# A change to a kernel

A Trainium2 kernel in raw Bass. Each change is traced through the code before it is run; then its result is given, and at the end why.

## The inputs

The reference program's inputs, by name, type and shape:

~~~text
dense_ctx: float32 [2048, 16]
ids: int32 [2048, 40]
tbl_0: float32 [1000, 32]
tbl_1: float32 [12500, 32]
tbl_2: float32 [1250, 32]
tbl_3: float32 [1250, 32]
tbl_4: float32 [12500, 32]
tbl_5: float32 [125000, 32]
tbl_6: float32 [125000, 32]
tbl_7: float32 [125000, 32]
tbl_8: float32 [12500, 32]
tbl_9: float32 [1250, 32]
tbl_10: float32 [1000, 32]
tbl_11: float32 [12500, 32]
tbl_12: float32 [12500, 32]
tbl_13: float32 [12500, 32]
tbl_14: float32 [125000, 32]
tbl_15: float32 [125000, 32]
tbl_16: float32 [1250, 32]
tbl_17: float32 [125000, 32]
tbl_18: float32 [12500, 32]
tbl_19: float32 [12500, 32]
tbl_20: float32 [12500, 32]
tbl_21: float32 [12500, 32]
tbl_22: float32 [1250, 32]
tbl_23: float32 [1250, 32]
tbl_24: float32 [1000, 32]
tbl_25: float32 [12500, 32]
tbl_26: float32 [12500, 32]
tbl_27: float32 [1250, 32]
tbl_28: float32 [1250, 32]
tbl_29: float32 [12500, 32]
tbl_30: float32 [1000, 32]
tbl_31: float32 [12500, 32]
tbl_32: float32 [12500, 32]
tbl_33: float32 [12500, 32]
tbl_34: float32 [1000, 32]
tbl_35: float32 [12500, 32]
tbl_36: float32 [1250, 32]
tbl_37: float32 [1250, 32]
tbl_38: float32 [1000, 32]
tbl_39: float32 [1000, 32]
W_top1: float32 [796, 512]
b_top1: float32 [512]
W_top2: float32 [512, 256]
b_top2: float32 [256]
W_top3: float32 [256, 1]
L0_rec_bilinear_matrices: float32 [780, 32, 32]
~~~

## The kernel

This version passes the check below. Parts that the changes do not touch are left out, as marked.

~~~python
import numpy as np
import concourse.bass as bass
import concourse.mybir as mybir
from contextlib import ExitStack
F32 = mybir.dt.float32
F16 = mybir.dt.float16
BF16 = mybir.dt.bfloat16
I32 = mybir.dt.int32
ALU = mybir.AluOpType
ACT = mybir.ActivationFunctionType
P = 128
FIELDS, DIM = 40, 32
BATCH, DENSE = 2048, 16
H1, H2 = 512, 256
CF = P // DIM
CHUNKS = FIELDS // CF
PAIRS = FIELDS * (FIELDS - 1) // 2
ROWS = [256, 512, 512, 512, 256]
OFF = [sum(ROWS[:o]) for o in range(len(ROWS))]
BLOCKS = len(ROWS)
NB = max(ROWS)
SUBS = NB // P
assert sum(ROWS) == BATCH
CHUNK_OF_STEP = [CHUNKS - 1 - c for c in range(CHUNKS)]
def units_of(a):
    twin = [(a, a)] if a % 2 == 0 else []
    across = [(a, J) for J in range(CHUNKS - 1, a, -1)]
    return across + twin if a else twin + across
UNITS = [u for a in CHUNK_OF_STEP for u in units_of(a)]
NU = len(UNITS)
FIRST_UNIT = {c: UNITS.index(units_of(a)[0]) for c, a in enumerate(CHUNK_OF_STEP) if units_of(a)}
UPT = 8
ZT = (NU + UPT - 1) // UPT
DENSE_SLOT = UPT - 1
assert NU % UPT < UPT and NU % UPT and DENSE == CF * CF
def slot_runs():
    runs = []
    for t in range(ZT):
        ks = range(t * UPT, min(NU, (t + 1) * UPT))
        for a in CHUNK_OF_STEP:
            js = [UNITS[k][1] for k in ks if UNITS[k][0] == a]
            first = min([k for k in ks if UNITS[k][0] == a], default=0) - t * UPT
            if a in js:
                runs.append((t, a, a, a, first))
                js.remove(a)
                first += 1
            if js:
                runs.append((t, a, min(js), max(js), first))
    return runs
RUNS = slot_runs()
SLOT = {(a, J): slot + J - lo for _, a, lo, hi, slot in RUNS for J in range(lo, hi + 1)}
assert len(SLOT) == NU
CYCLES, FIRST_CYCLE = [], []
for _o in range(BLOCKS):
    _k = 0
    FIRST_CYCLE.append(len(CYCLES))
    while _k < NU:
        _ks = [_k]
        while (len(_ks) * ROWS[_o] < NB and _ks[-1] + 1 < NU and (_ks[-1] + 1) % UPT
               and UNITS[_ks[-1] + 1][0] == UNITS[_k][0]):
            _ks.append(_ks[-1] + 1)
        CYCLES.append((_o, _ks))
        _k += len(_ks)
G = len(CYCLES)
FIRST_CYCLE.append(G)
CYCLE_OF = {(o, k): g for g, (o, ks) in enumerate(CYCLES) for k in ks}
def pair(i, j):
    return i * (FIELDS - 1) - i * (i - 1) // 2 + (j - i - 1)
W_WIDTH = [P * len(units_of(a)) for a in CHUNK_OF_STEP]
W_START = [sum(W_WIDTH[:c]) for c in range(CHUNKS)]
W_COLS = sum(W_WIDTH)
def w_col(a, J):
    return W_START[CHUNK_OF_STEP.index(a)] + P * (J - a - (a % 2))
def back_pairs(a):
    return [(CF - 1 - f, CF - 1 - g, pair(CF * (a + 1) + f, CF * (a + 1) + g))
            for f in range(CF) for g in range(f + 1, CF)]
W_LOADS = [0 if a == CHUNKS - 1 else CF + (len(back_pairs(a)) if a % 2 == 0 else 0) for a in CHUNK_OF_STEP]
W1_LOADS = []
for _t, _a, _lo, _hi, _slot in RUNS:
    for _i in range(CF * _a, CF * _a + CF):
        _j = max(CF * _lo, _i + 1)
        if _j < CF * _hi + CF:
            W1_LOADS.append((_t, DIM * (_i - CF * _a) + CF * _slot + _j - CF * _lo, pair(_i, _j), CF * _hi + CF - _j))
    if _lo == _a:
        for _r, _q, _p in back_pairs(_a):
            W1_LOADS.append((_t, DIM * _r + CF * _slot + _q, _p, 1))
for _r in range(CF):
# ... lines 88 to 100 stand in the diff
MISC_AT = {g: [] for g in range(-1, G)}
def depth(job):
    return KC if job[0] == "look" else MLP_DEPTH[job[2]]
def place(jobs, first, last):
    weight = {job: 3 * NB if job[0] == "look" else 4 * ROWS[job[1]] for job in jobs}
    total = sum(weight[job] * depth(job) for job in jobs)
    done = 0
    for job in jobs:
        JOBS.append(job)
        for i in range(depth(job)):
            MISC_AT[first + done * (last - first) // total].append(job + (i,))
# ... lines 112 to 136 stand in the diff
FIRST_TURN = [min(n for n, t in enumerate(TURNS) if t[0] == o) for o in range(BLOCKS)]
TWINS = [(o, a) for o in range(BLOCKS) for a in CHUNK_OF_STEP if a % 2 == 0]
TWIN_CYCLE = [CYCLE_OF[(o, UNITS.index((a, a)))] for o, a in TWINS]
TWIN_AT = {g: [] for g in range(-2, G)}
MIX_AT = {g: [] for g in range(-2, G)}
def turn_cycle(o, J):
    return next((g for g in TURN_AT if (o, CHUNK_OF_STEP.index(J)) in TURN_AT[g]), -2)
for _n, (_o, _a) in enumerate(TWINS):
# ... lines 145 to 150 stand in the diff
    if 0 <= _g + 1 < G:
# ... lines 152 to 163 stand in the diff
            return ctx.enter_context(nc.sbuf_tensor(name, shape, dt))
        def ps(name, shape):
            return ctx.enter_context(nc.psum_tensor(name, shape, F32))
        def sem(name):
            return ctx.enter_context(nc.semaphore(name))
        NL = len(LOOKED)
# ... lines 170 to 183 stand in the diff
        z = sb("z", [P, Z_SLOTS, NB])
        W1 = sb("W1", [P, ZT, H1])
        W2 = sb("W2", [P, H1 // P, H2])
        W3 = sb("W3", [P, H2 // P])
        b1 = sb("b1", [P, H1 // P])
# ... lines 189 to 203 stand in the diff
        select = sb("select", [P, 2 * DIM - CF])
        idx_rows = nc.dram_tensor("idx_rows", (NL, BATCH), F16).ap()
        U = ps("U", [P, 2 * U_SLOTS, NB])
        bank_z = ps("bank_z", [P, NB])
# ... lines 208 to 213 stand in the diff
        hi_split, rest_made, mid_split, mid_rest_made, low_split = (
            sem("hi_split"), sem("rest_made"), sem("mid_split"), sem("mid_rest_made"), sem("low_split"))
# ... lines 216 to 227 stand in the diff
        z_kept, z_read = sem("z_kept"), sem("z_read")
        mlp_full, misc_kept = sem("mlp_full"), sem("misc_kept")
        y_stored = sem("y_stored")
# ... lines 231 to 241 stand in the diff
            o, i = divmod(n, len(RINGED))
            return 2 * (CYCLE_OF[(o, UNITS.index((0, RINGED[i])))] + 1)
# ... lines 244 to 250 stand in the diff
            sp.dma_start(idx[:, 0:ROWS[0] // P, :], tiles[:, 0:ROWS[0] // P, :]).then_inc(ids_loaded, 16)
            def load_W(c):
                a = CHUNK_OF_STEP[c]
                for r in range(CF):
                    i = CF * a + r
                    first = i + 1 if a % 2 == 0 else CF * a + CF
                    at = w_col(a, a) + (r + 1) * DIM if a % 2 == 0 else w_col(a, a + 1)
                    if first < FIELDS:
                        sp.dma_start(W[r * DIM:(r + 1) * DIM, at:W_START[c] + W_WIDTH[c]
                                       ].rearrange("d (j e) -> d j e", e=DIM),
                                     bil[pair(i, first):pair(i, FIELDS - 1) + 1].rearrange("j d e -> d j e")
                                     ).then_inc(W_landed[c], 16)
                for r, q, p in back_pairs(a) if a % 2 == 0 else []:
# ... lines 264 to 274 stand in the diff
                for t in range(ROWS[o] // P):
                    sp.dma_start(dense[:, t, :, CF * DENSE_SLOT:],
                                 dense_ctx[OFF[o] + t * P:OFF[o] + t * P + P, :].rearrange("p (r s) -> p r s", s=CF)
                                 ).then_inc(dense_loaded, 16)
            def store_y(o):
                sp.wait_ge(misc_kept, JOB[("mlp", o, RESULTS - 1)] + 1)
                sp.dma_start(out[OFF[o]:OFF[o] + ROWS[o], :].rearrange("n o -> o n"), y[0:1, 0:ROWS[o]]
                             ).then_inc(y_stored, 16)
            load_tab(sp, 0, 36)
            load_tab(sp, 0, 37)
            sp.wait_ge(stage_zeroed, 1)
            load_tab(sp, 0, 38)
            load_tab(sp, 0, 39)
# ... lines 288 to 294 stand in the diff
            load_wide(1, 0)
# ... lines 296 to 321 stand in the diff
        @block.gpsimd
        def _(pool):
            nc.gpsimd.memset(ident[:], 0.0).then_inc(ident_made, 1)
            nc.gpsimd.iota(row_of_i[:], pattern=[[1, KC]], base=0, channel_multiplier=KC).then_inc(row_of_made, 1)
            pool.wait_ge(ident_made, 1)
# ... lines 327 to 340 stand in the diff
                                ap=idx[:, OFF[o] // P + t, field:field + 1], axis=0),
                        ).then_inc(gathered[n % R_SLOTS], 16)
        @block.scalar
# ... lines 344 to 357 stand in the diff
                act.wait_ge(summed, CYCLE_OF[(o, min(NU, t * UPT + UPT) - 1)] + 1)
                at = o * ZT + t
                if at >= Z_SLOTS:
                    earlier, part = divmod(at - Z_SLOTS, ZT)
                    if part < ZT - 1:
                        act.wait_ge(z_read, earlier * (ZT - 1) + part + 1)
                    else:
                        act.wait_ge(mlp_full, earlier * RESULTS + H1 // P)
                nc.scalar.activation(z[:, at % Z_SLOTS, 0:ROWS[o]], bank_z[:, 0:ROWS[o]], ACT.Copy
                                     ).then_inc(z_kept, 1)
            def keep_turn(o, c):
# ... lines 369 to 394 stand in the diff
                    act.wait_ge(multiplied, 2 * (TWIN_CYCLE[n - 1] + 1))
                wait_kept(o, a + 1)
                for r in range(CF):
                    nc.scalar.activation(x_twin[r * DIM:(r + 1) * DIM, 1, 0:N],
                                         x_of(o, a + 1)[(CF - 1 - r) * DIM:(CF - r) * DIM, :], ACT.Copy)
                for r in range(2):
                    nc.scalar.activation(x_twin[r * DIM:(r + 1) * DIM, 0, 0:N],
                                         x_of(o, a + 1)[(CF - 1 - r) * DIM:(CF - r) * DIM, :], ACT.Copy)
            def mix_twin(n):
                (o, a), N = TWINS[n], ROWS[TWINS[n][0]]
                wait_kept(o, a)
                nc.scalar.activation(x_twin[2 * DIM:, 0, 0:N], x_of(o, a)[2 * DIM:, :], ACT.Copy
                                     ).then_inc(twin_copied, 1)
            def keep_mlp(o, j, bank):
                N = ROWS[o]
                act.wait_ge(mlp_full, o * RESULTS + j + 1)
                if j < H1 // P:
                    done = nc.scalar.activation(h1[:, j, 0:N], bank[:, 0:N], ACT.Relu, bias=b1[:, j:j + 1])
                elif j < RESULTS - 1:
                    m = j - H1 // P
                    done = nc.scalar.activation(h2[:, m, 0:N], bank[:, 0:N], ACT.Relu, bias=b2[:, m:m + 1])
                else:
                    if o:
                        act.wait_ge(y_stored, o * 16)
                    done = nc.scalar.activation(y[0:1, 0:N], bank[0:1, 0:N], ACT.Copy)
                done.then_inc(misc_kept, 1)
            act.wait_ge(wide_full, 1)
            nc.scalar.activation(idx_wide[0][:, :, 0:ROWS[0]].rearrange("p (b s) n -> p b s n", s=2),
                                 U[0:KP, 4:6, :].rearrange("p b (s n) -> p b s n", s=2), ACT.Copy
                                 ).then_inc(wide_made, 1)
            split_hi(0)
            split_mid(0)
            act.wait_ge(idx_T_full, 1)
            nc.scalar.activation(idx_T, U[0:NL, 0:BATCH // NB, :].rearrange("p b n -> p (b n)"), ACT.Copy
                                 ).then_inc(idx_T_made, 1)
            act.wait_ge(idx_T_made, 1)
            act.dma_start(idx_rows[:, :], idx_T).then_inc(idx_stored, 16)
            keep_look(0, 0)
            split_hi(1)
            nc.scalar.activation(dense[:].rearrange("p t r d -> p t (r d)"),
                                 ident[:].unsqueeze(1).to_broadcast([P, SUBS, P]), ACT.Copy, scale=0.0)
            nc.scalar.activation(W1[:].rearrange("p t n -> p (t n)").rearrange("p (b n) -> p b n", n=P),
# ... lines 437 to 444 stand in the diff
                        keep_z(o, ks[-1] // UPT)
                if g == G:
                    break
                for kind, o, j, i in MISC_AT.get(g, []):
                    if i == JOB_PARTS[(kind, o, j)] - 1:
                        if kind == "look":
                            keep_look(o, j)
                        else:
                            keep_mlp(o, j, misc)
# ... lines 454 to 459 left out
            for j in range(RESULTS):
                keep_mlp(BLOCKS - 1, j, misc if j == 0 else U[:, j - 1, :])
        @block.vector
        def _(dve):
            nc.vector.memset(stage[0][3 * DIM:, 2:4, :], 0.0)
            nc.vector.memset(stage[1][3 * DIM:, 0:1, :], 0.0).then_inc(stage_zeroed, 1)
            dve.wait_ge(ident_made, 2)
# ... lines 467 to 504 stand in the diff
                N = ROWS[o]
                at = 2 * (U_USE[("half", g, h)] % U_SLOTS)
                to = prod[:, (2 * g + h) % P_SLOTS]
                if 2 * g + h >= P_SLOTS:
                    dve.wait_ge(summed, (2 * g + h - P_SLOTS) // 2 + 1)
                dve.wait_ge(U_made, 2 * g + h + 1)
                Js = [UNITS[k][1] for k in ks]
                m = 0
                while m < len(ks):
                    n = 1
                    if UNITS[ks[m]][0] == Js[m]:
                        if h == 0:
                            nc.vector.tensor_tensor(to[:, 0, m * N:(m + 1) * N], U[:, at, m * N:(m + 1) * N],
                                                    x_of(o, Js[m]), ALU.mult)
                            last = nc.vector.tensor_tensor(to[:, 1, m * N:(m + 1) * N],
                                                           U[:, at + 1, m * N:(m + 1) * N],
                                                           x_twin[:, 0, 0:N], ALU.mult)
                        else:
                            last = nc.vector.tensor_tensor(to[:, :, m * N:(m + 1) * N],
                                                           U[:, at:at + 2, m * N:(m + 1) * N],
                                                           x_twin[:, :, 0:N], ALU.mult)
                    else:
                        while (m + n < len(ks) and UNITS[ks[m + n]][0] != Js[m + n]
                               and Js[m] in RINGED and Js[m + n] in RINGED
# ... lines 529 to 532 left out
                        else:
                            xs = x_of(o, Js[m]).unsqueeze(1)
                        last = nc.vector.tensor_tensor(
                            to[:, :, m * N:(m + n) * N].rearrange("p r (m n) -> p r m n", m=n),
                            U[:, at:at + 2, m * N:(m + n) * N].rearrange("p r (m n) -> p r m n", m=n),
                            xs.unsqueeze(1).to_broadcast([P, 2, n, N]), ALU.mult)
                    m += n
                last.then_inc(multiplied, 1)
            dve.wait_ge(row_of_f_made, 1)
            for k in range(ONES):
# ... lines 543 to 549 stand in the diff
            nc.vector.memset(select[:], 0.0).then_inc(select_zeroed, 1)
            dve.wait_ge(select_zeroed, 1)
            for s in range(CF):
                at = CF * (UPT - 1) + s
                last = nc.vector.memset(select[s * DIM:(s + 1) * DIM, at:at + 1], 1.0)
            last.then_inc(constants, 1)
            for g in range(-1, G):
# ... lines 557 to 582 stand in the diff
                                                start=(k == 0 and part == 0), stop=(k == KC - 1 and part == 2),
                                                skip_group_check=True)
                last.then_inc(ones_used, 1)
            def wait_U(user):
                n = U_USE[user]
                if n >= U_SLOTS:
                    prior = U_USERS[n - U_SLOTS]
                    if prior[0] == "half":
                        pe.wait_ge(multiplied, 2 * prior[1] + prior[2] + 1)
                    else:
                        pe.wait_ge(turn_kept, TURN[prior[1:]] + 1)
                return 2 * (n % U_SLOTS)
            def turn(o, c):
                n = TURN[(o, c)]
# ... lines 597 to 607 stand in the diff
                last.then_inc(turned, 1)
            def project(g):
                o, ks = CYCLES[g]
# ... lines 611 to 621 stand in the diff
                    if UNITS[k] == (a, a):
                        pe.wait_ge(twin_copied, TWINS.index((o, a)) + 1)
                for h in range(2):
                    at = wait_U(("half", g, h))
                    for m, k in enumerate(ks):
                        at_W = w_col(a, UNITS[k][1])
                        for r in (2 * h, 2 * h + 1):
                            row = slice(r * DIM, (r + 1) * DIM)
                            if UNITS[k] != (a, a):
                                last = nc.tensor.matmul(U[:, at + r % 2, m * N:(m + 1) * N], W[row, at_W:at_W + P],
                                                        x_of(o, a)[row, :], start=True, stop=True,
                                                        skip_group_check=True)
                                continue
                            for side in range(2):
                                own = side == 0 and r == 0 or side == 1 and r < CF - 1
                                x = x_of(o, a)[row, :] if own else x_twin[row, 1, 0:N]
                                last = nc.tensor.matmul(U[side * P // 2:(side + 1) * P // 2, at + r % 2,
                                                          m * N:(m + 1) * N],
                                                        W[row, at_W + side * P // 2:at_W + (side + 1) * P // 2], x,
                                                        start=True, stop=True, skip_group_check=True)
                    last.then_inc(U_made, 1)
            def sum_up(g):
                o, ks = CYCLES[g]
                N, t = ROWS[o], ks[0] // UPT
                if ks[0] % UPT == 0 and g:
                    pe.wait_ge(z_kept, o * ZT + t)
                pe.wait_ge(multiplied, 2 * g + 2)
                for m, k in enumerate(ks):
                    slot = SLOT[UNITS[k]]
                    sel = select[:, CF * (UPT - 1 - slot):CF * (UPT - 1 - slot) + DIM]
                    for r in range(CF):
                        last = nc.tensor.matmul(bank_z[r * DIM:(r + 1) * DIM, 0:N], sel,
                                                prod[:, (2 * g + r // 2) % P_SLOTS, r % 2, m * N:(m + 1) * N],
                                                start=(k == t * UPT), stop=(k % UPT == UPT - 1),
                                                skip_group_check=True)
                if ks[-1] == NU - 1:
                    pe.wait_ge(dense_loaded, 16 * sum(ROWS[:o + 1]) // P)
                    for h in range(N // P):
                        for r in range(CF):
                            last = nc.tensor.matmul(bank_z[r * DIM:(r + 1) * DIM, h * P:(h + 1) * P],
                                                    dense[:, h, r, :], ident[:], start=False, stop=True,
                                                    skip_group_check=True)
                last.then_inc(summed, 1)
            def mlp(o, j, t, bank):
                N, depth = ROWS[o], MLP_DEPTH[j]
                if o == 0 and j == 0 and t == 0:
                    pe.wait_ge(mlp_loaded, 16 * MLP_LOADS)
                if j == 0:
                    pe.wait_ge(z_kept, o * ZT + t + 1)
                for q in range(CF if j < RESULTS - 1 else 1):
                    if j < H1 // P:
                        lhs = W1[:, t, j * P + q * DIM:j * P + (q + 1) * DIM]
                        rhs = z[:, (o * ZT + t) % Z_SLOTS, 0:N]
                    elif j < RESULTS - 1:
                        m = j - H1 // P
                        lhs = W2[:, t, m * P + q * DIM:m * P + (q + 1) * DIM]
                        rhs = h1[:, t, 0:N]
                    else:
                        lhs, rhs = W3[:, t:t + 1], h2[:, t, 0:N]
                    res = bank[q * DIM:(q + 1) * DIM, 0:N] if j < RESULTS - 1 else bank[0:1, 0:N]
                    last = nc.tensor.matmul(res, lhs, rhs, start=(t == 0), stop=(t == depth - 1),
                                            skip_group_check=True)
                if t == depth - 1:
                    last.then_inc(mlp_full, 1)
                elif j == H1 // P - 1:
                    last.then_inc(z_read, 1)
            pe.wait_ge(ident_h_made, 1)
            pe.wait_ge(idx_h_made, 1)
            for s in range(CF):
                for t in range(ROWS[0] // P):
                    last = nc.tensor.matmul(U[0:KP, 4 + s // 2, (s % 2 * (ROWS[0] // P) + t) * P:][:, 0:P],
                                            idx_h[:, t, s:s + 1].to_broadcast([P, KP]), ident_h[:],
# ... lines 694 to 700 stand in the diff
            last.then_inc(idx_T_full, 1)
            for k in range(KC):
                look(0, 0, k)
            pe.wait_ge(constants, 1)
            pe.wait_ge(idx_T_made, 1)
            for g in range(-2, G):
                if 0 <= g + 1 < G:
# ... lines 708 to 710 left out
                for kind, o, j, i in MISC_AT.get(g, []):
                    if kind == "look":
                        look(o, j, i)
                    else:
                        if i == 0:
                            pe.wait_ge(misc_kept, JOB[(kind, o, j)])
                        mlp(o, j, i, misc)
                for o, c in TURN_AT[g]:
                    turn(o, c)
            o, n = BLOCKS - 1, JOB[("mlp", BLOCKS - 1, 0)]
            pe.wait_ge(misc_kept, n)
            for t in range(ZT - 1):
                mlp(o, 0, t, misc)
            sum_up(G - 1)
            for j in range(1, H1 // P):
                for t in range(ZT - 1):
                    mlp(o, j, t, U[:, j - 1, :])
            for j in range(H1 // P):
                mlp(o, j, ZT - 1, misc if j == 0 else U[:, j - 1, :])
            for t in range(H1 // P):
                pe.wait_ge(misc_kept, n + t + 1)
                for j in (4, 5):
                    mlp(o, j, t, U[:, j - 1, :])
            for t in range(H2 // P):
                pe.wait_ge(misc_kept, n + 4 + t + 1)
                mlp(o, 6, t, U[:, 5, :])
def kernel(**inputs):
# ... lines 738 to 741 left out
    for name, value in inputs.items():
# ... lines 743 to 745 left out
    out = nc.dram_tensor("out_y", (BATCH, 1), F32, kind="ExternalOutput").ap()
    dlrm_tower(nc, args["dense_ctx"], args["ids"], [args[f"tbl_{f}"] for f in range(FIELDS)], args["W_top1"],
# ... lines 748 to 750 left out
~~~

## The check

Each version is built for the chip and then run in the instruction-level simulator with its race detector on. The run must end, and the outputs must be finite and agree with the reference within bounds. A version can fail by a data race, a semaphore race, a deadlock, NaN or inf, wrong values, a read of memory that it has not written, or a refusal by the build. The simulator fills memory that was never written with NaN and refuses most reads of bytes that still belong to an earlier tile.

## Change 1, to the kernel above

~~~diff
--- before.py
+++ after.py
@@ -88,13 +88,28 @@
     W1_LOADS.append((ZT - 1, DIM * _r + CF * DENSE_SLOT, PAIRS + CF * _r, CF))
 MLP_LOADS = len(W1_LOADS) + 4
 KC, KP = 10, 125
-LOOKED = [36, 37, 38, 39, 0, 2, 3]
-GROUPS = [(9, [36, 37, 38, 39]), (0, [0, 2, 3])]
-VOCAB = {36: 1250, 37: 1250, 38: 1000, 39: 1000, 0: 1000, 2: 1250, 3: 1250}
-GATHERED = [[f for f in range(CF) if CF * a + f not in LOOKED] for a in CHUNK_OF_STEP]
-GROUP_OF_STEP = {CHUNK_OF_STEP.index(a): q for q, (a, _) in enumerate(GROUPS)}
-RINGED = [J for J in CHUNK_OF_STEP if J not in [a for a, _ in GROUPS]]
-LOOK_COL = {(o, J): sum(ROWS[:o]) * len(GROUPS) + ROWS[o] * q for o in range(BLOCKS) for q, (J, _) in enumerate(GROUPS)}
+GROUPS = [[36, 37, 38, 39], [0, 2, 3], [24, 9, 22, 23], [28, 30, 27]]
+LOOKED = [f for fs in GROUPS for f in fs]
+VOCAB = {36: 1250, 37: 1250, 38: 1000, 39: 1000, 0: 1000, 2: 1250, 3: 1250, 24: 1000, 9: 1250, 22: 1250, 23: 1250,
+         28: 1250, 30: 1000, 27: 1250}
+FIRST_LOOK = [0, 0, 1, 1]
+SPLIT_ORDER = [0, 1, 3, 2]
+SPLIT_AT = {1: 1, 3: 4, 2: 7}
+def looks_of(o, J):
+    return [q for q, fs in enumerate(GROUPS) if o >= FIRST_LOOK[q] and any(f // CF == J for f in fs)]
+def gathered_fields(o, a):
+    return [f for f in range(CF) if not any(CF * a + f in GROUPS[q] for q in looks_of(o, a))]
+GATHERED = {(o, c): gathered_fields(o, a) for o in range(BLOCKS) for c, a in enumerate(CHUNK_OF_STEP)}
+def pieces(fields):
+    found = []
+    for f in fields:
+        J, q = f // CF, f % CF
+        if found and found[-1][0] == J and found[-1][2] == q and found[-1][1] != 1:
+            found[-1] = (J, found[-1][1], q + 1)
+        else:
+            found.append((J, q, q + 1))
+    return found
+RINGED = CHUNK_OF_STEP[1:-1]
 MLP_DEPTH = [ZT] * (H1 // P) + [H1 // P] * (H2 // P) + [H2 // P]
 RESULTS = len(MLP_DEPTH)
 JOBS = [("look", 0, 0)]
@@ -112,25 +127,23 @@
             done += weight[job]
 def mlp_jobs(o, js=range(RESULTS)):
     return [("mlp", o, j) for j in js]
-place([("look", o, q) for o, q in ((1, 0), (0, 1), (2, 0), (1, 1), (3, 0))], 0, FIRST_CYCLE[1])
-place(mlp_jobs(0, (0, 1)) + [("look", 2, 1)] + mlp_jobs(0, (2, 3)) + [("look", 4, 0)] + mlp_jobs(0, (4, 5))
-      + [("look", 3, 1)] + mlp_jobs(0, (6,)) + [("look", 4, 1)], FIRST_CYCLE[1], FIRST_CYCLE[2] - 1)
-for _o in range(2, BLOCKS):
-    place(mlp_jobs(_o - 1), FIRST_CYCLE[_o], FIRST_CYCLE[_o + 1] - 1)
+place([("look", 1, 0), ("look", 0, 1), ("look", 1, 3), ("look", 1, 2)], 0, FIRST_CYCLE[1])
+for _o in range(1, BLOCKS):
+    _mlp, _next = mlp_jobs(_o - 1), _o + 1 < BLOCKS
+    place(_mlp[:2] + [("look", _o, 1)] + _mlp[2:4] + [("look", _o + 1, 0)] * _next + _mlp[4:]
+          + [("look", _o + 1, 3), ("look", _o + 1, 2)] * _next, FIRST_CYCLE[_o], FIRST_CYCLE[_o + 1] - 1)
 for _j in range(RESULTS):
     JOBS.append(("mlp", BLOCKS - 1, _j))
 JOB = {job: n for n, job in enumerate(JOBS)}
 JOB_PARTS = {job: depth(job) for job in JOBS}
 LOOK_ORDER = [job[1:] for job in JOBS if job[0] == "look"]
 LOOK_PART = {(o, q, k): n * KC + k for n, (o, q) in enumerate(LOOK_ORDER) for k in range(KC)}
-assert len(LOOK_ORDER) == len(GROUPS) * BLOCKS
-WIDE_ORDER = [[o for o, g in LOOK_ORDER if g == q] for q in range(len(GROUPS))]
-assert all(w == list(range(BLOCKS)) for w in WIDE_ORDER)
-TABS_SPLIT_AT = 1
+assert all(LOOK_ORDER.index((o, q)) >= 0 for q in range(len(GROUPS)) for o in range(FIRST_LOOK[q], BLOCKS))
+SPLIT = {q: n for n, q in enumerate(SPLIT_ORDER)}
 TURN_AT = {g: [] for g in range(-2, G)}
 for _o in range(BLOCKS):
     for _c in range(CHUNKS):
-        if GATHERED[_c]:
+        if GATHERED[(_o, _c)]:
             TURN_AT[max(-2, CYCLE_OF[(_o, FIRST_UNIT[_c])] - (3 if _o else 2))].append((_o, _c))
 TURNS = [t for g in range(-2, G) for t in TURN_AT[g]]
 TURN = {t: n for n, t in enumerate(TURNS)}
@@ -145,6 +158,7 @@
     _mix = max(turn_cycle(_o, _a), TWIN_CYCLE[_n] - 3)
     MIX_AT[_mix].append(_n)
     TWIN_AT[min(_mix, max(turn_cycle(_o, _a + 1), TWIN_CYCLE[_n - 1] + 1 if _n else -2))].append(_n)
+BURST, PAUSE = 8, 3
 U_SLOTS = 3
 U_USERS = []
 for _g in range(-2, G):
@@ -152,12 +166,12 @@
         U_USERS += [("half", _g + 1, 0), ("half", _g + 1, 1)]
     U_USERS += [("turn",) + t for t in TURN_AT[_g]]
 U_USE = {user: n for n, user in enumerate(U_USERS)}
-X_SLOTS, R_SLOTS, P_SLOTS, Z_SLOTS, ONES = 10, 12, 6, 10, 4
-assert all(sum(m[0] == "look" for m in ms) <= ONES // 2 for ms in MISC_AT.values())
+X_SLOTS, R_SLOTS, P_SLOTS, Z_SLOTS, ONES = 12, 7, 6, 10, 4
+assert all(sum(m[0] == "look" for m in ms) < ONES for ms in MISC_AT.values())
 def x_slot(o, J):
     return (o * len(RINGED) + RINGED.index(J)) % X_SLOTS
 def turned_with(slot, n):
-    return sum((ROWS[o] // P) * len(GATHERED[c]) for o, c in TURNS[:n + 1] if TURN[(o, c)] % R_SLOTS == slot)
+    return sum((ROWS[o] // P) * len(GATHERED[(o, c)]) for o, c in TURNS[:n + 1] if TURN[(o, c)] % R_SLOTS == slot)
 def dlrm_tower(nc, dense_ctx, ids, tables, W_top1, b_top1, W_top2, b_top2, W_top3, bil, out):
     with ExitStack() as ctx:
         def sb(name, shape, dt=F32):
@@ -170,14 +184,14 @@
         idx = sb("idx", [P, BATCH // P, FIELDS], I32)
         idx_h = sb("idx_h", [P, BATCH // P, NL], F16)
         ident_h = sb("ident_h", [P, P], F16)
-        idx_wide = [sb(f"idx_wide{q}", [KP, len(fs), NB], F16) for q, (_, fs) in enumerate(GROUPS)]
+        idx_wide = [sb(f"idx_wide{n}", [KP, CF, NB], F16) for n in range(2)]
         row_of = sb("row_of", [P, KC])
         row_of_i = sb("row_of_i", [P, KC], I32)
         tabs = sb("tabs", [P, NL, 3, KC * DIM], BF16)
         ones = sb("ones", [KP, ONES, CF, NB], BF16)
         rows = sb("rows", [P, R_SLOTS, SUBS, CF, DIM])
         x_T = sb("x_T", [P, X_SLOTS, NB])
-        x_look = sb("x_look", [P, BATCH * len(GROUPS)])
+        x_look = sb("x_look", [P, 3, NB])
         x_twin = sb("x_twin", [P, 2, NB])
         W = sb("W", [P, W_COLS])
         prod = sb("prod", [P, P_SLOTS, 2, NB])
@@ -189,15 +203,14 @@
         b2 = sb("b2", [P, H2 // P])
         h1 = sb("h1", [P, H1 // P, NB])
         h2 = sb("h2", [P, H2 // P, NB])
-        y = sb("y", [1, NB])
+        y = sb("y", [P, NB])
         prods = prod[:].rearrange("p s r n -> p (s r n)")
         spare_z = z[:, ZT:, :].rearrange("p s n -> p (s n)")
-        spare_h = h2[:].rearrange("p m n -> p (m n)")
-        T0, T1 = (len(fs) * KC * DIM for _, fs in GROUPS)
-        stage = [prods[:, 0:T0].rearrange("p (f n) -> p f n", n=KC * DIM),
-                 spare_z[:, 0:T1].rearrange("p (f n) -> p f n", n=KC * DIM)]
-        rest = [prods[:, T0:2 * T0].rearrange("p (f n) -> p f n", n=KC * DIM),
-                spare_h[:, 0:T1].rearrange("p (f n) -> p f n", n=KC * DIM)]
+        spare_h, spare_h1, spare_W = (t[:].rearrange("p m n -> p (m n)") for t in (h2, h1, W2))
+        TABS = [len(fs) * KC * DIM for fs in GROUPS]
+        stage = [prods[:, 0:TABS[0]], spare_z[:, 0:TABS[1]], spare_h1[:, 0:TABS[2]], spare_W[:, 0:TABS[3]]]
+        rest = [prods[:, TABS[0]:2 * TABS[0]], spare_h[:, 0:TABS[1]], spare_z[:, 0:TABS[2]], spare_h[:, 0:TABS[3]]]
+        stage, rest = ([t.rearrange("p (f n) -> p f n", n=KC * DIM) for t in ts] for ts in (stage, rest))
         idx_T = h1[:].rearrange("p m n -> p (m n)")[0:NL, :].bitcast(F16)[:, 0:BATCH]
         dense = sb("dense", [P, SUBS, CF, DIM])
         ident = sb("ident", [P, P])
@@ -208,6 +221,7 @@
         misc = ps("misc", [P, NB])
         ids_loaded, ids_rest_loaded = sem("ids_loaded"), sem("ids_rest_loaded")
         W_zeroed, stage_zeroed, W1_zeroed = sem("W_zeroed"), sem("stage_zeroed"), sem("W1_zeroed")
+        late_stage_zeroed = sem("late_stage_zeroed")
         select_zeroed, constants = sem("select_zeroed"), sem("constants")
         ident_made, row_of_made = sem("ident_made"), sem("row_of_made")
         tabs_landed = [sem(f"tabs_landed{q}") for q in range(len(GROUPS))]
@@ -216,12 +230,12 @@
         idx_h_made, idx_h_rest_made, idx_T_full, idx_T_made = sem("idx_h_made"), sem("idx_h_rest_made"), sem("idx_T_full"), sem("idx_T_made")
         ident_h_made, wide_full, wide_made = sem("ident_h_made"), sem("wide_full"), sem("wide_made")
         idx_stored = sem("idx_stored")
-        wide_landed = [sem(f"wide_landed{q}") for q in range(len(GROUPS))]
+        wide_landed = [sem(f"wide_landed{n}") for n in range(2)]
         row_of_f_made = sem("row_of_f_made")
         ones_made, ones_used = sem("ones_made"), sem("ones_used")
         gathered = [sem(f"gathered{s}") for s in range(R_SLOTS)]
         turned, turn_kept = sem("turned"), sem("turn_kept")
-        twin_copied = sem("twin_copied")
+        twin_copied, paused = sem("twin_copied"), sem("paused")
         W_landed = [sem(f"W_landed{c}") for c in range(CHUNKS)]
         mlp_loaded = sem("mlp_loaded")
         U_made, multiplied, summed = sem("U_made"), sem("multiplied"), sem("summed")
@@ -231,11 +245,11 @@
         dense_loaded = sem("dense_loaded")
         block = ctx.enter_context(nc.Block())
         def load_tab(queue, q, f):
-            queue.dma_start(stage[q][0:VOCAB[f] // KC, GROUPS[q][1].index(f), :],
+            queue.dma_start(stage[q][0:VOCAB[f] // KC, GROUPS[q].index(f), :],
                             tables[f].rearrange("(p k) d -> p (k d)", k=KC)).then_inc(tabs_landed[q], 16)
         def group_cols(q):
-            at = LOOKED.index(GROUPS[q][1][0])
-            return slice(at, at + len(GROUPS[q][1]))
+            at = LOOKED.index(GROUPS[q][0])
+            return slice(at, at + len(GROUPS[q]))
         def tab_cols(h):
             return slice(h * KC // 2 * DIM, (h + 1) * KC // 2 * DIM)
         def last_use(n):
@@ -244,7 +258,14 @@
         def x_of(o, J):
             if J in RINGED:
                 return x_T[:, x_slot(o, J), 0:ROWS[o]]
-            return x_look[:, LOOK_COL[(o, J)]:LOOK_COL[(o, J)] + ROWS[o]]
+            return x_look[:, o % 2 if J else 2, 0:ROWS[o]]
+        def free_of(o, J):
+            if J in RINGED:
+                n = o * len(RINGED) + RINGED.index(J) - X_SLOTS
+                return last_use(n) if n >= 0 else 0
+            if J == 0:
+                return 2 * FIRST_CYCLE[o]
+            return 2 * (CYCLE_OF[(o - 2, UNITS.index((0, J)))] + 1) if o > 1 else 0
         @block.sync
         def _(sp):
             tiles = ids.rearrange("(t p) f -> p t f", p=P)
@@ -264,11 +285,12 @@
                     at = w_col(a, a) + q * DIM
                     sp.dma_start(W[r * DIM:(r + 1) * DIM, at:at + DIM], bil[p]).then_inc(W_landed[c], 16)
             def load_wide(o, q):
-                if o:
-                    sp.wait_ge(ones_made, (LOOK_ORDER.index((o - 1, q)) + 1) * KC)
-                sp.dma_start(idx_wide[q][:, :, 0:ROWS[o]],
+                n = LOOK_ORDER.index((o, q))
+                if n > 1:
+                    sp.wait_ge(ones_made, (n - 1) * KC)
+                sp.dma_start(idx_wide[n % 2][:, 0:len(GROUPS[q]), 0:ROWS[o]],
                              idx_rows[group_cols(q), OFF[o]:OFF[o] + ROWS[o]].partition_broadcast(KP)
-                             ).then_inc(wide_landed[q], 16)
+                             ).then_inc(wide_landed[n % 2], 16)
             def load_dense(o):
                 if o:
                     sp.wait_ge(summed, FIRST_CYCLE[o])
@@ -288,7 +310,7 @@
             sp.dma_start(idx[:, ROWS[0] // P:, :], tiles[:, ROWS[0] // P:, :]).then_inc(ids_rest_loaded, 16)
             sp.wait_ge(W_zeroed, 1)
             load_W(1)
-            for f in GROUPS[1][1]:
+            for f in GROUPS[1]:
                 load_tab(sp, 1, f)
             load_W(2)
             sp.wait_ge(idx_stored, 16)
@@ -296,26 +318,32 @@
             load_wide(0, 1)
             load_W(3)
             load_W(4)
+            sp.wait_ge(late_stage_zeroed, 1)
+            for q in (3, 2):
+                for f in GROUPS[q]:
+                    load_tab(sp, q, f)
             sp.wait_ge(W1_zeroed, 1)
             load_dense(0)
-            load_wide(2, 0)
             for c in range(5, CHUNKS):
                 load_W(c)
-            load_wide(1, 1)
-            load_wide(3, 0)
-            for t, row, at, m in W1_LOADS:
+            load_wide(1, 3)
+            for t, row, at, m in W1_LOADS[:len(W1_LOADS) // 2]:
                 sp.dma_start(W1[row:row + m, t, :], W_top1[at:at + m, :]).then_inc(mlp_loaded, 16)
+            load_wide(1, 2)
+            for t, row, at, m in W1_LOADS[len(W1_LOADS) // 2:]:
+                sp.dma_start(W1[row:row + m, t, :], W_top1[at:at + m, :]).then_inc(mlp_loaded, 16)
+            sp.wait_ge(rest_made, 2 * SPLIT[3] + 2)
             sp.dma_start(W2[:], W_top2.rearrange("(m p) n -> p m n", p=P)).then_inc(mlp_loaded, 16)
             with nc.allow_non_contiguous_dma(reason="biases and output column, a few values"):
                 sp.dma_start(W3[:], W_top3.rearrange("(m p) o -> p (m o)", p=P)).then_inc(mlp_loaded, 16)
                 sp.dma_start(b1[:], b_top1.rearrange("(m p) -> p m", p=P)).then_inc(mlp_loaded, 16)
                 sp.dma_start(b2[:], b_top2.rearrange("(m p) -> p m", p=P)).then_inc(mlp_loaded, 16)
-            load_wide(2, 1)
-            load_wide(4, 0)
-            load_wide(3, 1)
-            load_wide(4, 1)
             for o in range(1, BLOCKS):
+                load_wide(o, 1)
                 load_dense(o)
+                if o + 1 < BLOCKS:
+                    for q in (0, 3, 2):
+                        load_wide(o + 1, q)
                 store_y(o - 1)
             store_y(BLOCKS - 1)
             sp.wait_ge(y_stored, 16 * BLOCKS)
@@ -327,14 +355,27 @@
             nc.gpsimd.affine_select(out=ident[:], in_=ident[:], compare_op=ALU.not_equal, fill=1.0, base=0,
                                     pattern=[[-1, P]], channel_multiplier=1).then_inc(ident_made, 1)
             pool.wait_ge(ids_loaded, 16)
+            pool.wait_ge(ident_made, 2)
+            begun = pauses = 0
             for n, (o, c) in enumerate(TURNS):
                 if n >= R_SLOTS:
                     pool.wait_ge(turned, n - R_SLOTS + 1)
-                for f in GATHERED[c]:
+                left = ROWS[o] // P * len(GATHERED[(o, c)]) - 1
+                for f in GATHERED[(o, c)]:
                     field = CF * CHUNK_OF_STEP[c] + f
-                    if n == FIRST_TURN[1] and f == GATHERED[c][0]:
+                    if n == FIRST_TURN[1] and f == GATHERED[(o, c)][0]:
                         pool.wait_ge(ids_rest_loaded, 16)
                     for t in range(ROWS[o] // P):
+                        if begun and begun % BURST == 0:
+                            pool.wait_ge(gathered[slot], landed)
+                            for _ in range(PAUSE):
+                                if pauses:
+                                    pool.wait_ge(paused, pauses)
+                                nc.gpsimd.memset(y[DIM:2 * DIM, :], 0.0).then_inc(paused, 1)
+                                pauses += 1
+                        begun += 1
+                        slot, landed = n % R_SLOTS, 16 * (turned_with(n % R_SLOTS, n) - left)
+                        left -= 1
                         nc.gpsimd.indirect_dma_start(
                             out=rows[:, n % R_SLOTS, t, f, :], out_offset=None, in_=tables[field][:, :],
                             in_offset=bass.IndirectOffsetOnAxis(
@@ -344,14 +385,14 @@
         def _(act):
             def split_hi(q):
                 fs = group_cols(q)
-                act.wait_ge(tabs_landed[q], 16 * len(GROUPS[q][1]))
+                act.wait_ge(tabs_landed[q], 16 * len(GROUPS[q]))
                 for h in range(2):
                     nc.scalar.activation(tabs[0:KP, fs, 0, tab_cols(h)], stage[q][0:KP, :, tab_cols(h)], ACT.Copy
                                          ).then_inc(hi_split, 1)
             def split_mid(q):
                 fs = group_cols(q)
                 for h in range(2):
-                    act.wait_ge(rest_made, 2 * q + h + 1)
+                    act.wait_ge(rest_made, 2 * SPLIT[q] + h + 1)
                     nc.scalar.activation(tabs[0:KP, fs, 1, tab_cols(h)], rest[q][0:KP, :, tab_cols(h)], ACT.Copy
                                          ).then_inc(mid_split, 1)
             def keep_z(o, t):
@@ -369,26 +410,27 @@
                 n, N = TURN[(o, c)], ROWS[o]
                 at = 2 * (U_USE[("turn", o, c)] % U_SLOTS)
                 J = CHUNK_OF_STEP[c]
-                if J in RINGED and o * len(RINGED) + RINGED.index(J) >= X_SLOTS:
-                    act.wait_ge(multiplied, last_use(o * len(RINGED) + RINGED.index(J) - X_SLOTS))
+                if free_of(o, J):
+                    act.wait_ge(multiplied, free_of(o, J))
                 act.wait_ge(turned, n + 1)
-                lo, hi = DIM * GATHERED[c][0], DIM * GATHERED[c][-1] + DIM
-                nc.scalar.activation(x_of(o, J)[lo:hi, :], U[lo:hi, at, 0:N], ACT.Copy).then_inc(turn_kept, 1)
+                for _, lo, hi in pieces([CF * J + f for f in GATHERED[(o, c)]]):
+                    last = nc.scalar.activation(x_of(o, J)[lo * DIM:hi * DIM, :], U[lo * DIM:hi * DIM, at, 0:N],
+                                                ACT.Copy)
+                last.then_inc(turn_kept, 1)
             def keep_look(o, q):
-                N, (J, fs) = ROWS[o], GROUPS[q]
                 act.wait_ge(ones_used, LOOK_PART[(o, q, KC - 1)] + 1)
-                if q == 1:
-                    nc.scalar.activation(x_of(o, J)[0:DIM, :], misc[0:DIM, 0:N], ACT.Copy)
-                    last = nc.scalar.activation(x_of(o, J)[2 * DIM:, :], misc[2 * DIM:, 0:N], ACT.Copy)
-                else:
-                    last = nc.scalar.activation(x_of(o, J), misc[:, 0:N], ACT.Copy)
+                for J, lo, hi in pieces(GROUPS[q]):
+                    if free_of(o, J):
+                        act.wait_ge(multiplied, free_of(o, J))
+                    last = nc.scalar.activation(x_of(o, J)[lo * DIM:hi * DIM, :], misc[lo * DIM:hi * DIM, 0:ROWS[o]],
+                                                ACT.Copy)
                 last.then_inc(misc_kept, 1)
             def wait_kept(o, J):
                 c = CHUNK_OF_STEP.index(J)
-                if GATHERED[c]:
+                if GATHERED[(o, c)]:
                     act.wait_ge(turn_kept, TURN[(o, c)] + 1)
-                if c in GROUP_OF_STEP:
-                    act.wait_ge(misc_kept, JOB[("look", o, GROUP_OF_STEP[c])] + 1)
+                for q in looks_of(o, J):
+                    act.wait_ge(misc_kept, JOB[("look", o, q)] + 1)
             def copy_twin(n):
                 (o, a), N = TWINS[n], ROWS[TWINS[n][0]]
                 if n:
@@ -437,8 +479,11 @@
                                  ident[:].unsqueeze(1).to_broadcast([P, ZT * H1 // P, P]), ACT.Copy, scale=0.0
                                  ).then_inc(W1_zeroed, 1)
             for g in range(-2, G + 1):
-                if g == TABS_SPLIT_AT + 1:
-                    split_mid(1)
+                for q, at in SPLIT_AT.items():
+                    if g == at - 1 and q > 1:
+                        split_hi(q)
+                    if g == at + 1:
+                        split_mid(q)
                 if g >= 1:
                     o, ks = CYCLES[g - 1]
                     if ks[-1] % UPT == UPT - 1 or ks[-1] == NU - 1:
@@ -467,38 +512,42 @@
             nc.vector.tensor_copy(ident_h[:], ident[:]).then_inc(ident_h_made, 1)
             dve.wait_ge(row_of_made, 1)
             nc.vector.tensor_copy(row_of[:], row_of_i[:]).then_inc(row_of_f_made, 1)
-            def to_half(t0, t1):
-                nc.vector.tensor_copy(idx_h[:, t0:t1, 0:4], idx[:, t0:t1, 36:40])
-                nc.vector.tensor_copy(idx_h[:, t0:t1, 4:5], idx[:, t0:t1, 0:1])
-                return nc.vector.tensor_copy(idx_h[:, t0:t1, 5:7], idx[:, t0:t1, 2:4])
+            beside = [(LOOKED.index(f), f, n) for f, n in ((36, 4), (0, 1), (2, 2), (24, 1), (9, 1), (22, 2), (28, 1),
+                                                           (30, 1), (27, 1))]
+            def to_half(t0, t1, runs):
+                for at, f, n in runs:
+                    last = nc.vector.tensor_copy(idx_h[:, t0:t1, at:at + n], idx[:, t0:t1, f:f + n])
+                return last
             dve.wait_ge(ids_loaded, 16)
-            to_half(0, ROWS[0] // P).then_inc(idx_h_made, 1)
+            to_half(0, ROWS[0] // P, beside[:1]).then_inc(idx_h_made, 1)
             for a in range(0, CHUNKS, 2):
                 zero = nc.vector.memset(W[:, w_col(a, a):w_col(a, a) + P], 0.0)
             zero.then_inc(W_zeroed, 1)
+            nc.vector.memset(stage[2][3 * DIM:, 0:1, :], 0.0)
+            nc.vector.memset(stage[3][3 * DIM:, 1:2, :], 0.0).then_inc(late_stage_zeroed, 1)
             def split_rest(q):
                 fs = group_cols(q)
                 for h in range(2):
-                    dve.wait_ge(hi_split, 2 * q + h + 1)
+                    dve.wait_ge(hi_split, 2 * SPLIT[q] + h + 1)
                     nc.vector.tensor_tensor(rest[q][0:KP, :, tab_cols(h)], stage[q][0:KP, :, tab_cols(h)],
                                             tabs[0:KP, fs, 0, tab_cols(h)], ALU.subtract).then_inc(rest_made, 1)
             def split_low(q):
                 fs = group_cols(q)
                 for h in range(2):
-                    dve.wait_ge(mid_split, 2 * q + h + 1)
+                    dve.wait_ge(mid_split, 2 * SPLIT[q] + h + 1)
                     nc.vector.tensor_tensor(tabs[0:KP, fs, 2, tab_cols(h)], rest[q][0:KP, :, tab_cols(h)],
                                             tabs[0:KP, fs, 1, tab_cols(h)], ALU.subtract).then_inc(low_split, 1)
             def one_hot(o, q, k):
-                N, fs = ROWS[o], GROUPS[q][1]
-                n = LOOK_PART[(o, q, k)]
+                N, fs = ROWS[o], GROUPS[q]
+                n, job = LOOK_PART[(o, q, k)], LOOK_ORDER.index((o, q))
                 if k == 0:
-                    if o == 0 and q == 0:
+                    if job == 0:
                         dve.wait_ge(wide_made, 1)
                     else:
-                        dve.wait_ge(wide_landed[q], 16 * (o + q))
+                        dve.wait_ge(wide_landed[job % 2], 16 * ((job + 1) // 2))
                 if n >= ONES:
                     dve.wait_ge(ones_used, n - ONES + 1)
-                nc.vector.tensor_scalar(ones[:, n % ONES, 0:len(fs), 0:N], idx_wide[q][:, :, 0:N],
+                nc.vector.tensor_scalar(ones[:, n % ONES, 0:len(fs), 0:N], idx_wide[job % 2][:, 0:len(fs), 0:N],
                                         row_of[0:KP, k:k + 1], None, ALU.is_equal).then_inc(ones_made, 1)
             def multiply(g, h):
                 o, ks = CYCLES[g]
@@ -543,7 +592,8 @@
                 one_hot(0, 0, k)
             split_rest(0)
             dve.wait_ge(ids_rest_loaded, 16)
-            to_half(ROWS[0] // P, BATCH // P).then_inc(idx_h_rest_made, 1)
+            to_half(ROWS[0] // P, BATCH // P, beside[:1])
+            to_half(0, BATCH // P, beside[1:]).then_inc(idx_h_rest_made, 1)
             split_low(0)
             for k in range(ONES, KC):
                 one_hot(0, 0, k)
@@ -557,26 +607,27 @@
                 if g >= 0:
                     multiply(g, 0)
                     multiply(g, 1)
-                if g == TABS_SPLIT_AT:
-                    split_rest(1)
-                if g == TABS_SPLIT_AT + 1:
-                    split_low(1)
+                for q, at in SPLIT_AT.items():
+                    if g == at:
+                        split_rest(q)
+                    if g == at + 1:
+                        split_low(q)
                 for kind, o, q, k in MISC_AT.get(g + 1, []):
                     if kind == "look":
                         one_hot(o, q, k)
         @block.tensor
         def _(pe):
             def look(o, q, k):
-                N, (J, fs) = ROWS[o], GROUPS[q]
+                N, fs = ROWS[o], GROUPS[q]
                 n, job = LOOK_PART[(o, q, k)], JOB[("look", o, q)]
                 if k == 0 and job:
                     pe.wait_ge(misc_kept, job)
-                if o == 0 and k % (KC // 2) == 0:
-                    pe.wait_ge(low_split, 2 * q + k // (KC // 2) + 1)
+                if o == FIRST_LOOK[q] and k % (KC // 2) == 0:
+                    pe.wait_ge(low_split, 2 * SPLIT[q] + k // (KC // 2) + 1)
                 pe.wait_ge(ones_made, n + 1)
                 for part in range(3):
                     for s, field in enumerate(fs):
-                        f = field - CF * J
+                        f = field % CF
                         last = nc.tensor.matmul(misc[f * DIM:(f + 1) * DIM, 0:N],
                                                 tabs[0:KP, LOOKED.index(field), part, k * DIM:(k + 1) * DIM],
                                                 ones[:, n % ONES, s, 0:N],
@@ -597,11 +648,11 @@
                 at = wait_U(("turn", o, c))
                 pe.wait_ge(gathered[n % R_SLOTS], 16 * turned_with(n % R_SLOTS, n))
                 for t in range(ROWS[o] // P):
-                    if len(GATHERED[c]) == CF:
+                    if len(GATHERED[(o, c)]) == CF:
                         last = nc.tensor.transpose(U[:, at, t * P:(t + 1) * P],
                                                    rows[:, n % R_SLOTS, t].rearrange("p f d -> p (f d)"), ident[:])
                     else:
-                        for f in GATHERED[c]:
+                        for f in GATHERED[(o, c)]:
                             last = nc.tensor.matmul(U[f * DIM:(f + 1) * DIM, at, t * P:(t + 1) * P],
                                                     rows[:, n % R_SLOTS, t, f, :], ident[:], start=True, stop=True,
                                                     skip_group_check=True)
@@ -611,11 +662,11 @@
                 N, a = ROWS[o], UNITS[ks[0]][0]
                 c = CHUNK_OF_STEP.index(a)
                 if ks[0] == FIRST_UNIT[c]:
-                    if GATHERED[c]:
+                    if GATHERED[(o, c)]:
                         pe.wait_ge(turn_kept, TURN[(o, c)] + 1)
-                    looked = 0 if c == 1 else c
-                    if looked in GROUP_OF_STEP:
-                        pe.wait_ge(misc_kept, JOB[("look", o, GROUP_OF_STEP[looked])] + 1)
+                    for J in [a, CHUNKS - 1] if c == 1 else [a]:
+                        for q in looks_of(o, J):
+                            pe.wait_ge(misc_kept, JOB[("look", o, q)] + 1)
                     if o == 0:
                         pe.wait_ge(W_landed[c], 16 * W_LOADS[c])
                 for k in ks:
@@ -694,7 +745,7 @@
                                             start=True, stop=True, skip_group_check=True)
             last.then_inc(wide_full, 1)
             for t in range(BATCH // P):
-                if t == ROWS[0] // P:
+                if t == 0:
                     pe.wait_ge(idx_h_rest_made, 1)
                 last = nc.tensor.matmul(U[0:NL, t // SUBS, t % SUBS * P:(t % SUBS + 1) * P], idx_h[:, t, :], ident_h[:],
                                         start=True, stop=True, skip_group_check=True)
~~~

### Trace

1. Hunks in order.
- Tables: four `GROUPS`, `FIRST_LOOK`, `SPLIT_ORDER`, per-block `GATHERED`, `pieces`.
- Placement of look and mlp jobs.
- `BURST`/`PAUSE`; `X_SLOTS` 12, `R_SLOTS` 7.
- Buffers: `idx_wide` as a ring of two, `x_look` with 3 slots, `y` on 128 partitions, `stage`/`rest` aliases in `h1`, `W2`, `h2`, `z`.
- Semaphores `late_stage_zeroed`, `paused`, `wide_landed[n]`.
- `free_of`, sync load order, Pool pauses, ACT pieces and splits, DVE `to_half`, splits and `one_hot`, PE look and project waits.

2. Space per partition. `tabs` +13440, `idx_h` +224, `idx_wide` +1024, `rows` -10240, `x_T` +4096, `x_look` -10240: net -1696. `y` keeps 2048 bytes. The visible buffers sum to about 210208 bytes against about 208 KiB, so this shrinks.

3. Job order. The looks are (0,0) (1,0) (0,1) (1,3) (1,2) (1,1) (2,0) (2,3) (2,2) (2,1) ... (4,1), numbers 0 to 17. `load_wide` n=2 waits `ones_made` 10 (job 0 consumed) and refills `idx_wide[0]`. n=3 waits 20, n=17 waits 160. `one_hot` waits `16*((job+1)//2)`: job 1 gives 16 on [1], job 2 gives 16 on [0], job 4 gives 32 on [0]. Could two DMAs be in flight on one `wide_landed`? Load n needs job n-2 consumed, which itself waited on load n-2. None overlap.

4. Does sync block in a cycle? `load_wide(0,1)` now waits 10 one-hots. Those need `low_split` of group 0, whose tables and ids are queued earlier, and nothing from `load_W(3)`. `load_wide(1,2)` waits 30, which needs looks (0,0), (1,0) and (0,1). `load_wide(2,0)` follows `load_dense(1)`, which waits `summed` 25, the end of block 0, while look (2,0) is spread over block 1. `load_wide(2,2)` waits 70, i.e. (2,0) done, before `store_y(0)`. No cycle.

5. Index columns. `beside` puts 36..39 at 0..3, then 0 at 4, 2 and 3 at 5, 24 at 7, 9 at 8, 22 and 23 at 9, then 28, 30, 27 at 11, 12, 13, matching `LOOKED`. The wide transposes need columns 0..3 of the first tiles. The full transposes read all 14, and `if t == 0` now waits `idx_h_rest_made`, raised after the last copy. DVE reaches that copy after `split_rest(0)`, which needs `split_hi(0)`, which comes after `wide_full`. No deadlock.

6. Aliases. `stage[2]` is 1280 floats of `h1`, where `idx_T` occupies partitions 0..13. The memset touches partitions 96 up; the table DMAs come after sync's `wait_ge(idx_stored, 16)`. `stage[3]` needs 960 of `W2`'s 1024 floats. Is `W2` loaded over it too soon? Sync waits `rest_made` 2*2+2=6, the end of `split_rest(3)`, itself behind `hi_split` 6. `rest[3]` reuses `rest[1]` in `h2`: DVE's `split_low(1)` waits `mid_split` 4, so ACT's reads are over before g=4. `rest[2]` reuses `stage[1]` in z slots 7..9, first kept by block 1. The zero rows match vocab 1000: 24 at index 0, 30 at index 1. Rows 100..124 are written.

7. Split counters. ACT runs `split_hi(3)` at g=3 (`hi_split` 5,6) and `split_hi(2)` at g=6 (7,8). DVE runs rests at 4 and 7, ACT mids at 5 and 8, DVE lows at 5 and 8. `SPLIT` gives 3→2, 2→3, so the waits agree. Look (1,3) starts at cycle 12 and (1,2) at 18, after both.

8. Partition windows. Groups give (6,0,1), (2,1,2), (5,2,4) and (7,0,1), (7,2,3), (6,3,4). Gathered [1,2,3] would give 1..2 and 2..4, since a piece starting at 1 never grows. PSUM quadrant `field % CF` is distinct within a group, and quadrant 1 of group 3 is never read. Each quadrant gets its own `start`, which the Trainium skill's PSUM page says clears bank by written quadrant.

9. x ring. (o,J) reuses n=8o+i-12. For (1,2) chunk 2: n=2, chunk 6 of block 0, last used at cycle 22, so `free_of` is 46. `keep_look(1,2)` is at 25*39//40=24. For (2,2): last use is block 1 offset 44, the look's last part is at offset 48; blocks 2 and 3 also give 48. Thus ACT never waits for a cycle that it itself holds back. `x_look` slot 2 waits 2*FIRST_CYCLE[o]; chunk 9 alternates by parity and waits for two blocks back.

10. Does the DVE pair operand break when slots wrap? In block 4, chunks 5 and 4 take slots 11 and 0. The grouping condition continues into left-out lines 529 to 532; its first line has no closing bracket. It is not decided on the page, so no fault is read there.

11. Readiness. PE waits `looks_of` for a, and for c=1 also chunk 9. Later J operands were all earlier a, or chunk 9. ACT's own waits: `copy_twin` of (1,6) is at cycle 24 or later and needs look (1,3), kept at 18. `mix_twin` of (1,6) is at 26 or later and needs (1,2), kept at 24. Chunk 9's copy for block 2 waits a look kept near offset 28, while the copy is near 41. These precede on ACT's queue.

12. z slots under the new placement. In block 4, `keep_z(4,3)` at ACT offset 16 needs `z_read` 19 from `mlp(3,3,0)`, placed at 58368*24//93184=15. Its predecessor is kept at offset 14. Block 1 needs it at 32 and has it near 18. Looks per cycle stay at most 3, within the assertion.

13. Pool pauses. `landed` is 16*(total - left): for the first gather, `left`=count-1 gives the prior total plus one. At each pause the awaited value equals every increment issued on that slot, so no later DMA can supply it. The memset writes `y[32:64]`, ACT and the store use `y[0:1]`; successive memsets are chained by `paused`. Slot reuse waits `turned` n-6, so turn n-7 has been read.

14. Weighing. Bytes, counters and orderings close everywhere visible. The riskiest new access is the load of `W2` over `stage[3]`, closed by `sp.wait_ge(rest_made, 2 * SPLIT[3] + 2)`. What remains open is the left-out grouping condition. The forecast is a pass.

Verdict before the run: it passes the check (chance of passing: 80 in 100).

### Result

The version passed the check.

## Why change 1 passed

A near version deadlocked:

~~~text
DeadlockException: Deadlock detected!
simulate(): machine quiescent with 15 timeline(s) still parked — deadlock:
  Core 0: PE waits for DVE, DVE waits for PE.
  Core 0: PE is stuck at I-4623 (EventSemaphore, just before kernel.py:631): low_split (Sem118) is 2 and must be >= 3. DVE I-2810 (TensorTensor, kernel.py:538) would add 1, but comes 5 instructions after I-2802, where DVE is stuck; 5 more instructions would add to
~~~

From that version to this one:

~~~diff
--- before.py
+++ after.py
@@ -128,5 +128,5 @@
 def mlp_jobs(o, js=range(RESULTS)):
     return [("mlp", o, j) for j in js]
-place([("look", 0, 1), ("look", 1, 0), ("look", 1, 3), ("look", 1, 2)], 0, FIRST_CYCLE[1])
+place([("look", 1, 0), ("look", 0, 1), ("look", 1, 3), ("look", 1, 2)], 0, FIRST_CYCLE[1])
 for _o in range(1, BLOCKS):
     _mlp, _next = mlp_jobs(_o - 1), _o + 1 < BLOCKS
@@ -167,5 +167,5 @@
     U_USERS += [("turn",) + t for t in TURN_AT[_g]]
 U_USE = {user: n for n, user in enumerate(U_USERS)}
-X_SLOTS, R_SLOTS, P_SLOTS, Z_SLOTS, ONES = 10, 8, 6, 10, 4
+X_SLOTS, R_SLOTS, P_SLOTS, Z_SLOTS, ONES = 12, 7, 6, 10, 4
 assert all(sum(m[0] == "look" for m in ms) < ONES for ms in MISC_AT.values())
 def x_slot(o, J):
@@ -315,6 +315,6 @@
             load_W(2)
             sp.wait_ge(idx_stored, 16)
+            load_wide(1, 0)
             load_wide(0, 1)
-            load_wide(1, 0)
             load_W(3)
             load_W(4)
~~~

The fragile place is the first look of group 1. PE, before its parts 0 and 5, waits `pe.wait_ge(low_split, 2 * SPLIT[q] + k // (KC // 2) + 1)`, so 3 and then 4. DVE raises these in `split_low(1)` at g = 2, after both `multiply(2, h)`, which need `U_made` 5 and 6 from `project(2)`. PE reaches that only in its g = 1 trip.

Here `place([("look", 1, 0), ("look", 0, 1), ...], 0, FIRST_CYCLE[1])` gives look (0,1) the 11th to 20th of 40 parts over 25 cycles, so it starts at cycle 25*10//40 = 6. PE has long issued `project(2)` by then. Look (1,0) needs only group 0's splits, finished before the loop.

The near version put (0,1) first, at cycle 0. PE stopped there with `low_split` 2, needing 3, as the message says. DVE still had to pass cycle 2. I-2802 is not named; it is likely the one-hot n = 14, waiting for `ones_used` 11, which only the stuck look can give. The adding TensorTensor stands behind it.

The earlier passing kernel was protected by the same order: (0,1) began at 25*10//50 = 5. The rule comes from code and message. The slot counts and load order also differ; no separate run shows their effect.

On a chip. No chip run of this version is shown, and a pass in the simulator leaves that open.

The trace in hindsight. The deciding comparison, PE's first part of look (0,1) at cycle 6 against `split_low(1)` at g = 2, is missing. Step 7 makes it for the other groups ("Look (1,3) starts at cycle 12 and (1,2) at 18, after both") and leaves out group 1, the one the near version broke. Step 4 looks for cycles only from the sync queue. Step 14 names the load of `W2` as riskiest, a real alias that its wait closes, but not the tight spot. Step 10 rested on left-out lines; the pass settles that doubt for the simulator only. The recounted totals agree: 210208 bytes, 18 looks, cycles 24, 48 and 15.

To carry over. When jobs are reordered across in-order engine queues, compare for each job the loop trip of its first wait with the trip in which the other engine produces the value, and check that reaching that trip needs nothing queued behind the wait.
